# A change to a kernel

A Trainium2 kernel in raw Bass. Each change is traced through the code before it is run; then its result is given, and at the end why.

## The inputs

The reference program's inputs, by name, type and shape:

~~~text
x: float32 [625, 512]
src: int32 [20625]
dst: int32 [20625]
edge_type_4: int32 [20625]
edge_weight: float32 [20625]
L0_gnn_W_self: float32 [512, 512]
L0_gnn_b_self: float32 [512]
L0_gnn_W_rel: float32 [4, 512, 512]
L0_gnn_b_rel: float32 [4, 512]
L0_gnn_ln1_g: float32 [512]
L0_gnn_ln1_b: float32 [512]
L0_gnn_ln2_g: float32 [512]
L0_gnn_ln2_b: float32 [512]
L0_gnn_W_ffn1: float32 [512, 1024]
L0_gnn_b_ffn1: float32 [1024]
L0_gnn_W_ffn2: float32 [1024, 512]
L0_gnn_b_ffn2: float32 [512]
~~~

## The kernel

This version passes the check below. Parts that the changes do not touch are left out, as marked.

~~~python
from contextlib import ExitStack
import concourse.bass as bass
from concourse import mybir
F32 = mybir.dt.float32
F32R = mybir.dt.float32r
F16 = mybir.dt.float16
I32 = mybir.dt.int32
ALU = mybir.AluOpType
ACT = mybir.ActivationFunctionType
AX = mybir.AxisListType
P = 128
EPS = 1e-5
TO_INTEGER = 1.5 * 2.0 ** 23
def gnn_layer(nc, x, src, dst, etype, ew, W_self, b_self, W_rel, b_rel, ln1_g, ln1_b, ln2_g, ln2_b,
              W1, b1, W2, b2, out):
    N, D = x.shape
    E = src.shape[0]
    R = W_rel.shape[0]
    F = W1.shape[1]
    KD = D // P
    KF = F // P
    NT = 5
    TN = N // NT
    TP = TN + TN % 2
    TR = NT * R
    SPANS = [(0, TN - TN % 16), (TN - TN % 16, TN)]
    ROWS_IN = 16 * len(SPANS)
    EK = TN
    ET = E // EK
    EG = 3
    EP = ET // EG
    BW = 25
    HB = TN // BW
    NB = NT * HB
    SL = 8
    GROUPS = [[0, 1, 2], [3, 4]]
    NG = len(GROUPS)
    LG = max(len(blocks) for blocks in GROUPS)
    RATE, LAG, LEAD = 3.75, 6.0, 6.0
    WINDOW = [(max(0, -int((LAG - RATE * j) // 1)), min(BW, int((RATE * j + LEAD) // 1) + 1)) for j in range(SL)]
    WD = max(hi - lo for lo, hi in WINDOW)
    WD += WD % 2
    W0 = [min(lo, BW - WD) for lo, _ in WINDOW]
    R_STEP, KEY0 = 93, 34
    T_STEP = 3 * EK
    assert R_STEP * R <= T_STEP and T_STEP * NT <= 2048 and KEY0 + BW < R_STEP
    assert EK * ET == E and EG * EP == ET and TN * NT == N and BW * HB == TN and TR * BW <= 512
    SUMS = TN + 1
    OW = SUMS
    UC = 1024
    STAGES = 3
    WRING = 3
    RING = 2
    FG = [(0, 3 * TP), (3 * TP, 2 * TP)]
    UB = 6
    WARM = 28
    SUM_ROWS = [0, 32, 64]
    BK = SUM_ROWS[-1] + TR
    base = nc.sbuf_base + (-nc.sbuf_base) % 64
    def sb(name, shape, dt, kb):
        return nc.alloc_sbuf_tensor_at(name, shape, dt, offset=base + int(kb * 1024))
# ... lines 62 to 66 left out
    AT = [[sb("AT0_hi", [P, TR, TN], F32R, 132), sb("AT0_lo", [P, TR, TN], F32R, 142)],
# ... lines 68 to 72 left out
    wp = sb("wp", [P, RING, 2, SL, P], F16, 168)
    keq = sb("keq", [P, RING, SL, TR, WD], F16, 176)
    iota_win = sb("iota_win", [P, SL, TR, WD], F16, 184.75)
    eqp = sb("eqp", [P, SL, P], F16, 189.25)
    fields = sb("fields", [P, 5, ET + SL], F32, 191.25)
# ... lines 78 to 84 left out
    iota_p = sb("iota_p", [P, P], F16, 205)
# ... lines 86 to 89 left out
    TF = sb("TF", [EP, 5, EG * EK], F32, 66)
# ... lines 91 to 101 left out
    x1T_hi = sb("x1T_hi", [P, KD, NT, TP], F32R, 80)
    x1T_lo = sb("x1T_lo", [P, KD, NT, TP], F32R, 90)
# ... lines 104 to 135 left out
    gslot = small[:, 124:129]
    gkey = small[:, 129:130]
# ... lines 138 to 142 left out
    ps = nc.alloc_psum_tensor("ps", [P, 8, 512], F32)
    hT_all = hT[:, :, 0:4 * NT * TN].rearrange("p h (a k c m) -> p h a k c m", a=2, k=2, c=NT)
    ctx = ExitStack()
    with ctx:
        def sem(name):
            return ctx.enter_context(nc.semaphore(name))
# ... lines 149 to 193 left out
        xpad = sem("xpad")
# ... lines 195 to 197 left out
        blk_used = sem("blk_used")
        gen_m = sem("gen_m")
        gen_in = sem("gen_in")
        gen_used = sem("gen_used")
        A_ps = sem("A_ps")
        A_a = sem("A_a")
        A_b = sem("A_b")
        agg_ps = sem("agg_ps")
# ... lines 206 to 228 left out
        block = ctx.enter_context(nc.Block())
# ... lines 230 to 233 left out
        U_SELF = len(units)
# ... lines 235 to 238 left out
        U_REL = len(units)
# ... lines 240 to 245 left out
        NU = len(units)
        def stage_view(u):
            v = stage[u % STAGES][:, :]
            return v if U_REL <= u < U_W1 else v.rearrange("p (k n) -> p k n", k=2)
        def f32(ap):
            return ap.bitcast(F32)
        def group_of(n, g):
            return NG * n + g + 1
        def unit_read(engine, u):
            if u % 2 == 0:
                engine.wait_ge(unit_done, u // 2 + 1)
            elif u < U_SELF:
                engine.wait_ge(self_ps, NT)
            else:
                engine.wait_ge(T_ps, NT * ((u - U_SELF) // 2 + 1))
        def A_banks(g):
            return ps[:, NT:NT + len(GROUPS[g]), :]
        def A_bank(i):
            return ps[:, NT + GROUPS[0 if i in GROUPS[0] else 1].index(i), :]
        def h_bank(c):
            return ps[:, NT + c % 2, :]
        def agg_bank(c):
            return ps[:, c % 2, :]
        DEG, TURN = ps[:, 2, :], ps[:, 3, :]
        FIRSTS, WSUM = ps[:, 7, 0:NB], ps[:, 7, 64:65]
        FIELDS = [ps[0:EK, 7, 0:3 * ET], ps[0:EK, 6, 0:2 * ET]]
        COUNT = ps[:, 7, 504:505]
        def U_bank(i):
            return ps[:, [4, 5, 6, 7, 1, 0][i % UB], :]
        def ybank(c):
            return ps[:, [2, 3, 4][c % 3], :]
        @block.sync
        def _(sp):
            def load_x(c):
                for p0, p1 in SPANS:
                    sp.dma_start(x1[p0:p1, c, :], x[c * TN + p0:c * TN + p1, :]).then_inc(x_in[c], 16)
            def load(u):
                if u >= STAGES:
                    sp.wait_ge(w_lo, u - STAGES + 1)
                sp.dma_start(stage_view(u), units[u][0]).then_inc(stage_in[u % STAGES], 16)
            def sums_by_relation(c):
                sp.wait_ge(A_a, group_of(c, NG - 1))
                sp.wait_ge(A_b, group_of(c, NG - 1))
                if c >= 2:
                    sp.wait_ge(agg_ps, c - 1)
                for row, half in zip(SUM_ROWS, (0, 1, 0)):
                    sp.dma_start(f32(sums[row:row + TR, c % 2, :]),
                                 f32(AT[c % 2][half][SUMS:SUMS + 1, :, :])).then_inc(sums_in[c % 2], 16)
# ... lines 294 to 332 left out
        def _(pool):
            chain = [0]
            def link(ins):
                chain[0] += 1
                ins.then_inc(pchain, 1)
                pool.wait_ge(pchain, chain[0])
# ... lines 339 to 352 left out
            def x_rstd(c0, c1):
                link(g.tensor_scalar(var_e[:, c0:c1], mv[:, c0:c1, 1], EPS, None, ALU.add))
                g.tensor_tensor(rstd[:, c0:c1], var_e[:, c0:c1], mhalf[:, c0:c1], ALU.pow).then_inc(xrstd, 1)
# ... lines 356 to 367 left out
            for c in range(NT):
                pool.wait_ge(ln1_v, c + 1)
                g.tensor_scalar(ve1[0:TN, c:c + 1], mv1[0:TN, c, 1:2], EPS, None, ALU.add).then_inc(ln1_s, 1)
                pool.wait_ge(ln1_s, c + 1)
                g.tensor_tensor(rs1[0:TN, c:c + 1], ve1[0:TN, c:c + 1], mhalf[0:TN, 0:1], ALU.pow).then_inc(ln1_r, 1)
# ... lines 373 to 378 left out
        def _(act):
            a = nc.scalar
            act.dma_start(raw[:, 1, :], dst.rearrange("(p e) -> p e", p=EP)).then_inc(dst_in, 16)
            act.dma_start(raw[:, 3, :], ew.bitcast(I32).rearrange("(p e) -> p e", p=EP)).then_inc(edges_in, 16)
            act.dma_start(raw[:, 0, :], src.rearrange("(p e) -> p e", p=EP)).then_inc(edges_in, 16)
            act.dma_start(raw[:, 2, :], etype.rearrange("(p e) -> p e", p=EP)).then_inc(edges_in, 16)
            def high_part(u):
                act.wait_ge(stage_in[u % STAGES], 16 * (u // STAGES + 1))
                if WRING <= u < U_REL:
                    unit_read(act, u - WRING)
                if u == U_REL:
                    act.wait_ge(blk_used, NB)
                if u == U_W1:
                    act.wait_ge(agg_ps, NT)
                a.copy(units[u][1], stage_view(u)).then_inc(w_hi, 1)
            def h_of(c):
                a.activation(x1[0:TN, c, :], x1[0:TN, c, :], ACT.Relu, scale=rstd[0:TN, c:c + 1],
                             bias=nmr[0:TN, c:c + 1]).then_inc(h_act, 1)
            def hT_high(c):
                act.wait_ge(hT_ps, c + 1)
                a.copy(hT_all[:, :, 0, :, c, :],
                       h_bank(c).rearrange("p (h k m) -> p h k m", h=2, k=2)[:, :, :, 0:TN]).then_inc(hT_a, 1)
            def T_high(r, s):
                act.wait_ge(T_ps, NT * r + s + 1)
                a.copy(T_hi[0:TN, r, s, :], ps[0:TN, s, :]).then_inc(T_a, 1)
            def A_high(n, g):
                act.wait_ge(A_ps, group_of(n, g))
                if n == 1 and g == 0:
                    unit_read(act, U_REL - 2)
                if n >= 2 and g == 0:
                    act.wait_ge(agg_ps, n - 1)
                    act.wait_ge(sums_in[n % 2], 48 * (n // 2))
                i0, nb = GROUPS[g][0], len(GROUPS[g])
                a.copy(AT[n % 2][0][:, :, i0 * BW:(i0 + nb) * BW].rearrange("p q (i d) -> p i q d", i=nb),
                       A_banks(g)[:, :, 0:TR * BW].rearrange("p i (q d) -> p i q d", q=TR)).then_inc(A_a, 1)
            def turn_act(c):
                act.wait_ge(xT_ps, c + 1)
                a.copy(x1T_hi[:, :, c, 0:TN],
                       TURN.rearrange("p (k m) -> p k m", k=KD)[:, :, 0:TN]).then_inc(xT_a, 1)
            act.wait_ge(blk_iotas, 1)
            a.activation(nm1, ones[:, 0:1], ACT.Relu).then_inc(table_in, 1)
            act.wait_ge(dst_in, 16)
            a.copy(TF[:, 4, :], raw[:, 1, :]).then_inc(dsts, 1)
            high_part(0)
            act.wait_ge(xnmr, 1)
            h_of(0)
            h_of(1)
            hT_high(0)
            hT_high(1)
            act.wait_ge(xnmr, 2)
            h_of(2)
            h_of(3)
# ... lines 431 to 486 left out
        def _(dve):
            v = nc.vector
            chain = [0]
            def link(ins):
                chain[0] += 1
                ins.then_inc(dchain, 1)
                dve.wait_ge(dchain, chain[0])
            def low_part(u):
                dve.wait_ge(w_hi, u + 1)
                v.tensor_tensor(units[u][2], stage_view(u), f32(units[u][1]), ALU.subtract).then_inc(w_lo, 1)
            def firsts(n):
                return [dve.value_load(f_i32[0:1, HB * n + i:HB * n + i + 1], min_val=0, max_val=ET)
                        for i in range(HB)]
            def row_stats(c):
                dve.wait_ge(x_in[c], ROWS_IN)
                return v.bn_stats(stats[0:TN, c, :], x1[0:TN, c, :])
            def row_means(c0, c1):
                for c in range(c0, c1):
                    i = v.bn_aggr(mv[0:TN, c, :], stats[0:TN, c, :])
                i.then_inc(xstat, 1)
            def x_nmr(c0, c1):
                v.scalar_tensor_tensor(out=nmr[:, c0:c1], in0=mv[:, c0:c1, 0], scalar=-1.0, in1=rstd[:, c0:c1],
                                       op0=ALU.mult, op1=ALU.mult).then_inc(xnmr, 1)
            def hT_low(c):
                dve.wait_ge(hT_a, c + 1)
                v.tensor_tensor(hT_all[:, :, 1, :, c, :],
                                h_bank(c).rearrange("p (h k m) -> p h k m", h=2, k=2)[:, :, :, 0:TN],
                                f32(hT_all[:, :, 0, :, c, :]), ALU.subtract).then_inc(hT_b, 1)
# ... lines 515 to 549 left out
            link(v.tensor_scalar(scale, scale, 2.0 ** 14, None, ALU.mult))
            v.tensor_scalar(scale.bitcast(I32), scale.bitcast(I32), 0x7F800000, None, ALU.bitwise_and).then_inc(scale_in, 1)
            hT_low(2)
            dve.wait_ge(fcnt, 1)
            v.tensor_copy(f_i32[:, 0:NB], FIRSTS).then_inc(first_in, 1)
            v.tensor_copy(fcol[:, :], FIRSTS).then_inc(first_in, 1)
            hT_low(3)
# ... lines 557 to 563 left out
            v.scalar_tensor_tensor(out=TF[:, 3, :], in0=raw[:, 3, :].bitcast(F32), scalar=scale[0:EP],
                                   in1=TF[:, 2, :], op0=ALU.mult, op1=ALU.subtract).then_inc(efields, 1)
            low_part(1)
            dve.wait_ge(first_in, 1)
# ... lines 568 to 578 left out
            dve.wait_ge(eT, 1)
            for f0, f1 in ((0, 3), (3, 5)):
                i = v.tensor_copy(
                    fields[0:EK, f0:f1, 0:ET].rearrange("e f (p g) -> e f g p", g=EG),
                    FIELDS[f0 // 3].rearrange("e (f g p) -> e f g p", f=f1 - f0, g=EG))
                i.then_inc(turned, 1)
            def build(b):
                if b >= 1:
                    dve.wait_ge(blk_in, b)
                v.tensor_tensor(slot[0:EK, :, :, :],
                                fields[0:EK, 0:4, bass.ds(r[b % HB], SL)].unsqueeze(3).broadcast_to([EK, 4, SL, 2]),
                                key_off[0:EK, b, :].unsqueeze(2).unsqueeze(3).broadcast_to([EK, 4, SL, 2]),
                                ALU.subtract).then_inc(picked, 1)
                def spread(i, n):
                    return slot[0:EK, i, :, :].unsqueeze(2).broadcast_to([EK, SL, n, 2])
                def by_pairs(ap):
                    return ap.rearrange("e s (n z) -> e s n z", z=2)
                dve.wait_ge(picked, b + 1)
                v.tensor_tensor(by_pairs(eqp[0:EK, :, 0:OW]),
                                iota_p[0:EK, 0:OW].rearrange("e (n z) -> e n z", z=2).unsqueeze(1)
                                .broadcast_to([EK, SL, OW // 2, 2]),
                                spread(0, OW // 2), ALU.is_equal).then_inc(eq_in, 1)
                if b >= RING:
                    dve.wait_ge(blk_used, b - RING + 1)
                v.tensor_tensor(by_pairs(keq[0:EK, b % RING, :, :, :].rearrange("e s q d -> e s (q d)")),
                                by_pairs(iota_win[0:EK, :, :, :].rearrange("e s q d -> e s (q d)")),
                                spread(1, TR * WD // 2), ALU.is_equal)
                dve.wait_ge(eq_in, b + 1)
                for part in range(2):
                    i = v.tensor_tensor(by_pairs(wp[0:EK, b % RING, part, :, :]), by_pairs(eqp[0:EK, :, :]),
                                        spread(2 + part, P // 2), ALU.mult)
                i.then_inc(blk_in, 1)
            def gen_keys():
                return keq[:, 0, :, :, :].rearrange("p s q d -> p (s q d)")[:, 0:TR * BW].rearrange(
                    "p (q d) -> p q d", q=TR)
            def general(n, g):
                done = HB * n + GROUPS[g][-1] + 1
                with dve.If(flag > 0):
                    dve.wait_ge(blk_used, done)
                    for i in GROUPS[g]:
                        b = HB * n + i
                        with dve.Fori(0, ET) as t:
                            v.tensor_copy(gslot[0:EK, :], fields[0:EK, :, bass.ds(t, 1)].squeeze(2)).then_inc(gen_m, 1)
                            dve.wait_ge(gen_m, t * 5 + (b * ET * 5 + 1))
                            v.tensor_scalar(gkey[0:EK], gslot[0:EK, 4:5], float(b * BW), -1.0,
                                            ALU.subtract, ALU.max).then_inc(gen_m, 1)
                            dve.wait_ge(gen_m, t * 5 + (b * ET * 5 + 2))
                            v.scalar_tensor_tensor(out=gkey[0:EK], in0=gkey[0:EK], scalar=float(BW),
                                                   in1=gslot[0:EK, 4:5], op0=ALU.min,
                                                   op1=ALU.subtract).then_inc(gen_m, 1)
                            dve.wait_ge(gen_m, t * 5 + (b * ET * 5 + 3))
                            v.scalar_tensor_tensor(out=gkey[0:EK], in0=gkey[0:EK], scalar=float(KEY0),
                                                   in1=gslot[0:EK, 1:2], op0=ALU.add, op1=ALU.add).then_inc(gen_m, 1)
                            v.tensor_scalar(eqp[0:EK, 0, 0:OW], iota_p[0:EK, 0:OW], gslot[0:EK, 0:1], None,
                                            ALU.is_equal).then_inc(gen_m, 1)
                            dve.wait_ge(gen_m, t * 5 + (b * ET * 5 + 5))
                            for part in range(2):
                                v.tensor_scalar(wp[0:EK, 0, part, 0, :], eqp[0:EK, 0, :],
                                                gslot[0:EK, 2 + part:3 + part], None, ALU.mult)
                            v.tensor_scalar(gen_keys()[0:EK, :, 0:WD], iota_win[0:EK, 0, :, :], gkey[0:EK], None,
                                            ALU.is_equal)
                            v.tensor_scalar(gen_keys()[0:EK, :, WD:BW], iota_win[0:EK, SL - 1, :, 2 * WD - BW:WD],
                                            gkey[0:EK], None, ALU.is_equal).then_inc(gen_in, 1)
                            dve.wait_ge(gen_used, t + (b * ET + 1))
            def A_low(n, g):
                dve.wait_ge(A_a, group_of(n, g))
                if n == 1 and g == 0:
                    unit_read(dve, U_REL - 1)
                i0, nb = GROUPS[g][0], len(GROUPS[g])
                cols = slice(i0 * BW, (i0 + nb) * BW)
                hi, lo = AT[n % 2]
                v.tensor_tensor(lo[:, :, cols].rearrange("p q (i d) -> p i q d", i=nb),
                                A_banks(g)[:, :, 0:TR * BW].rearrange("p i (q d) -> p i q d", q=TR),
                                f32(hi[:, :, cols]).rearrange("p q (i d) -> p i q d", i=nb),
                                ALU.subtract).then_inc(A_b, 1)
            def T_low(r, s):
                dve.wait_ge(T_a, NT * r + s + 1)
                v.tensor_tensor(T_lo[0:TN, r, s, :], ps[0:TN, s, :], f32(T_hi[0:TN, r, s, :]),
                                ALU.subtract).then_inc(T_b, 1)
            def self_add(c):
                dve.wait_ge(self_ps, c + 1)
                v.tensor_tensor(x1[0:TN, c, :], ps[0:TN, c, :], x1[0:TN, c, :], ALU.add).then_inc(self_ev, 1)
            def self_bias(c):
                dve.wait_ge(self_ev, c + 1)
                dve.wait_ge(consts_in, 16 * 4)
                link(v.tensor_tensor(x1[0:TN, c, :], x1[0:TN, c, :], bself_bc[0:TN, :], ALU.add))
            def ln1_sum(c):
                dve.wait_ge(deg_ps, c + 1)
                v.tensor_scalar(rdeg[0:TN, c:c + 1], DEG[0:TN, 0:1], scale[0:TN], None, ALU.max).then_inc(deg_m, 1)
                dve.wait_ge(deg_m, c + 1)
                v.reciprocal(rdeg[0:TN, c:c + 1], rdeg[0:TN, c:c + 1]).then_inc(deg_ev, 1)
                dve.wait_ge(agg_ps, c + 1)
                dve.wait_ge(deg_ev, c + 1)
                v.scalar_tensor_tensor(out=x1[0:TN, c, :], in0=agg_bank(c)[0:TN], scalar=rdeg[0:TN, c:c + 1],
                                       in1=x1[0:TN, c, :], op0=ALU.mult, op1=ALU.add).then_inc(agg_ev, 1)
            def ln1_stats(c):
                dve.wait_ge(agg_ev, c + 1)
                v.bn_stats(st1[0:TN], x1[0:TN, c, :]).then_inc(ln1_t, 1)
                dve.wait_ge(ln1_t, c + 1)
                v.bn_aggr(mv1[0:TN, c, :], st1[0:TN]).then_inc(ln1_v, 1)
            def ln1_apply(c):
                row = x1[0:TN, c, :]
                dve.wait_ge(ln1_v, c + 1)
                v.scalar_tensor_tensor(out=row, in0=row, scalar=mv1[0:TN, c, 0:1], in1=g1_bc[0:TN, :],
                                       op0=ALU.subtract, op1=ALU.mult).then_inc(ln1_c, 1)
                dve.wait_ge(ln1_c, c + 1)
                dve.wait_ge(ln1_r, c + 1)
                v.scalar_tensor_tensor(out=row, in0=row, scalar=rs1[0:TN, c:c + 1], in1=b1_bc[0:TN, :],
                                       op0=ALU.mult, op1=ALU.add).then_inc(x1_in, 1)
            def turn_low(c):
                dve.wait_ge(xT_a, c + 1)
                v.tensor_tensor(x1T_lo[:, :, c, 0:TN],
                                TURN.rearrange("p (k m) -> p k m", k=KD)[:, :, 0:TN],
                                f32(x1T_hi[:, :, c, 0:TN]), ALU.subtract).then_inc(xT_b, 1)
            low_part(2)
            self_add(0)
            self_add(1)
            dve.wait_ge(iotas, 1)
            dve.wait_ge(turned, 2)
            build(0)
            for c in range(2, NT):
                self_add(c)
            low_part(3)
            dve.wait_ge(first_in, 2)
            link(v.tensor_tensor(uu[:, :, :], fcol[0:EP, :].unsqueeze(1).broadcast_to([EP, EG, NB]),
                                 negt.unsqueeze(2).broadcast_to([EP, EG, NB]), ALU.add))
# ... lines 705 to 715 left out
                                   op0=ALU.is_gt, op1=ALU.mult)
            v.scalar_tensor_tensor(out=miss[:, 3, :, :], in0=from_min[:, :, :], scalar=float(LAG), in1=ov[:, :, :],
                                   op0=ALU.is_gt, op1=ALU.mult)
            link(v.scalar_tensor_tensor(out=miss[:, 4, :, :], in0=uu[:, :, :], scalar=0.5 - SL, in1=away[:, :, :],
                                        op0=ALU.is_gt, op1=ALU.mult))
            v.tensor_reduce(vsum, miss[:, :, :, :].rearrange("p a g b -> p (a g b)"), AX.X, ALU.add).then_inc(viol, 1)
            build(1)
            dve.wait_ge(vcnt, 1)
            v.tensor_copy(f_i32[:, NB:NB + 1], COUNT).then_inc(regs_in, 1)
            low_part(4)
            dve.wait_ge(brel_hi, 1)
            v.tensor_tensor(brel[SUM_ROWS[2]:BK, :], brel_raw[SUM_ROWS[2]:BK, :], f32(brel[SUM_ROWS[2]:BK, :]),
                            ALU.subtract).then_inc(brel_lo, 1)
            dve.wait_ge(regs_in, 1)
            flag = dve.value_load(f_i32[0:1, NB:NB + 1], min_val=0, max_val=1 << 20)
            for t in range(NT):
                T_low(0, t)
            build(2)
            general(0, 0)
            low_part(5)
            self_bias(0)
            build(3)
            low_part(6)
            A_low(0, 0)
            for t in range(NT):
                T_low(1, t)
            build(4)
            general(0, 1)
            low_part(7)
            self_bias(1)
            self_bias(2)
            r = firsts(1)
            build(5)
            low_part(8)
            A_low(0, 1)
            for t in range(NT):
                T_low(2, t)
            build(6)
            low_part(9)
            self_bias(3)
            build(7)
            general(1, 0)
            build(8)
            self_bias(4)
            for t in range(NT):
                T_low(3, t)
            A_low(1, 0)
            build(9)
            general(1, 1)
            r = firsts(2)
            build(10)
            A_low(1, 1)
            build(11)
            build(12)
            general(2, 0)
            build(13)
            ln1_sum(0)
            A_low(2, 0)
            build(14)
            general(2, 1)
            r = firsts(3)
            build(15)
            A_low(2, 1)
            ln1_stats(0)
            build(16)
            build(17)
            general(3, 0)
            ln1_apply(0)
            build(18)
            ln1_sum(1)
            A_low(3, 0)
            build(19)
            general(3, 1)
            r = firsts(4)
            build(20)
            A_low(3, 1)
            ln1_stats(1)
            build(21)
            turn_low(0)
            build(22)
            general(4, 0)
            build(23)
            f32pad = [f32(t[:, :, :, TN:TP]) for t in (x1T_hi, x1T_lo)]
            v.memset(f32pad[0], 0.0)
            v.memset(f32pad[1], 0.0).then_inc(xpad, 1)
            ln1_sum(2)
            A_low(4, 0)
            build(24)
            general(4, 1)
            ln1_apply(1)
            ln1_stats(2)
            A_low(4, 1)
            ln1_apply(2)
            ln1_sum(3)
            low_part(U_REL)
# ... lines 811 to 817 left out
            def add_late_rows(c):
                dve.wait_ge(late_in, ROWS_IN * NT + 16 * 3)
                dve.wait_ge(xT_ps, c + 1)
                v.tensor_tensor(x_again[0:TN, c, :], x_again[0:TN, c, :], b2_bc[0:TN, :], ALU.add)
                v.tensor_tensor(x1[0:TN, c, :], x1[0:TN, c, :], bf2_bc[0:TN, :], ALU.add).then_inc(x1b, 1)
            ln1_sum(4)
            ln1_stats(4)
# ... lines 825 to 827 left out
            for c0, n in FG:
                for f in range(KF):
# ... lines 830 to 835 left out
                    dve.wait_ge(U_a, i + 1)
                    v.tensor_tensor(ul, u32[:, i % 2, 0:n], f32(uh), ALU.subtract).then_inc(U_b, 1)
                    if 2 <= i <= KF // 2 + 1:
                        low_part(U_W1 + i - 2)
# ... lines 840 to 859 left out
        def _(pe):
            def mm(o, l, r, start, stop=False):
                return nc.tensor.matmul(o, l, r, start=start, stop=stop, skip_group_check=True)
            def turn_h(c):
                pe.wait_ge(h_act, c + 1)
                if c >= 2:
                    pe.wait_ge(hT_b, c - 1)
                for k in range(KD):
                    i = nc.tensor.transpose(h_bank(c)[:, k * P:k * P + TN], x1[0:TN, c, k * P:(k + 1) * P],
                                            ident[0:TN, 0:TN])
                i.then_inc(hT_ps, 1)
# ... lines 871 to 887 left out
            def build(b):
                i = b % HB
                if i in GROUPS[0]:
                    if b >= HB:
                        pe.wait_ge(A_b, group_of(b // HB - 1, NG - 1))
                else:
                    pe.wait_ge(A_b, group_of(b // HB, 0))
                pe.wait_ge(blk_in, b + 1)
                o = A_bank(i)[:, 0:TR * BW].rearrange("p (q d) -> p q d", q=TR)
                for j in range(SL):
                    lo, hi = WINDOW[j]
                    keys = keq[0:EK, b % RING, j, :, lo - W0[j]:hi - W0[j]]
                    for part in range(2):
                        last = mm(o[:, :, lo:hi], wp[0:EK, b % RING, part, j, :], keys, j == 0 and part == 0,
                                  j == SL - 1 and part == 1)
                last.then_inc(blk_used, 1)
            def gen_keys():
                return keq[:, 0, :, :, :].rearrange("p s q d -> p (s q d)")[:, 0:TR * BW].rearrange(
                    "p (q d) -> p q d", q=TR)
            def general_tile(i, start):
                o = A_bank(i)[:, 0:TR * BW].rearrange("p (q d) -> p q d", q=TR)
                mm(o, wp[0:EK, 0, 0, 0, :], gen_keys()[0:EK], start)
                return mm(o, wp[0:EK, 0, 1, 0, :], gen_keys()[0:EK], False)
            def finish_group(n, g):
                with pe.If(flag > 0):
                    for i in GROUPS[g]:
                        b = HB * n + i
                        pe.wait_ge(gen_in, b * ET + 1)
                        general_tile(i, True).then_inc(gen_used, 1)
                        with pe.Fori(1, ET) as t:
                            pe.wait_ge(gen_in, t + (b * ET + 1))
                            general_tile(i, False).then_inc(gen_used, 1)
                mm(A_bank(GROUPS[g][-1])[0:64, 0:2], zeros[:, :], zeros[:, 0:2], False, True).then_inc(A_ps, 1)
            def turn_x1(c):
                pe.wait_ge(x1_in, c + 1)
                if c >= 1:
                    pe.wait_ge(xT_b, c)
                for k in range(KD):
                    i = nc.tensor.transpose(TURN[:, k * P:k * P + TN], x1[0:TN, c, k * P:(k + 1) * P],
                                            ident[0:TN, 0:TN])
                i.then_inc(xT_ps, 1)
            def aggregate_hi(c, pairs):
                o = agg_bank(c)[0:TN]
                for q in pairs:
                    r, s = q // NT, q % NT
                    if q == 0:
                        pe.wait_ge(A_a, group_of(c, NG - 1))
                        if c >= 2:
                            pe.wait_ge(agg_ev, c - 1)
                    if c == 0 and s == 0:
                        pe.wait_ge(T_b, max(NT * (R - 1) + 2, NT * (r + 1)))
                    w = AT[c % 2][0][0:TN, s * R + r, :]
                    mm(o, w, T_hi[0:TN, r, s, :], q == 0)
                    mm(o, w, T_lo[0:TN, r, s, :], False)
            def aggregate_lo(c, pairs):
                o = agg_bank(c)[0:TN]
                for q in pairs:
                    r, s = q // NT, q % NT
                    if q == 0:
                        pe.wait_ge(A_b, group_of(c, NG - 1))
                    i = mm(o, AT[c % 2][1][0:TN, s * R + r, :], T_hi[0:TN, r, s, :], False, q == TR - 1)
                return i
            def biases(c):
                if c == 0:
                    pe.wait_ge(brel_lo, 1)
                pe.wait_ge(sums_in[c % 2], 48 * (c // 2 + 1))
                if c >= 1:
                    pe.wait_ge(deg_ev, c)
                w = sums[0:BK, c % 2, :]
                mm(agg_bank(c)[0:TN], w, brel[0:BK, :], False)
                mm(DEG[0:TN, 0:2], w, sum_ones[0:BK, :], True, True).then_inc(deg_ps, 1)
            def cols_of(t, k, c0, n):
                return t[:, k, :, :].rearrange("p c m -> p (c m)")[:, c0:c0 + n]
# ... lines 961 to 994 left out
            unit_product(1, 4).then_inc(self_ps, 1)
            def relation_half(u):
                for s in range(NT):
                    i = unit_product(u, s)
                    if u % 2:
                        i.then_inc(T_ps, 1)
                if u % 2 == 0:
                    i.then_inc(unit_done, 1)
# ... lines 1003 to 1006 left out
            pe.wait_ge(viol, 1)
            mm(COUNT, ones[0:EP, :], vsum, True, True).then_inc(vcnt, 1)
            relation_half(3)
            build(1)
            relation_half(4)
            pe.wait_ge(regs_in, 1)
            flag = pe.value_load(f_i32[0:1, NB:NB + 1], min_val=0, max_val=1 << 20)
            build(2)
            finish_group(0, 0)
            relation_half(5)
            build(3)
            relation_half(6)
            build(4)
            finish_group(0, 1)
            relation_half(7)
            build(5)
            relation_half(8)
            build(6)
            relation_half(9)
            build(7)
            finish_group(1, 0)
            for c in range(NT):
                n = c + 1
                aggregate_hi(c, range(0, 10))
                if n < NT:
                    build(HB * n + 3)
                aggregate_hi(c, range(10, 14))
                if c == 2:
                    turn_x1(0)
                if c == 4:
                    turn_x1(2)
                if n < NT:
                    build(HB * n + 4)
                    finish_group(n, 1)
                aggregate_hi(c, range(14, TR))
                biases(c)
                if n + 1 < NT:
                    build(HB * (n + 1))
                aggregate_lo(c, range(0, 7))
                if n + 1 < NT:
                    build(HB * (n + 1) + 1)
                aggregate_lo(c, range(7, 14))
                if n + 1 < NT:
                    build(HB * (n + 1) + 2)
                    finish_group(n + 1, 0)
                aggregate_lo(c, range(14, TR)).then_inc(agg_ps, 1)
                if c == 3:
                    turn_x1(1)
            pe.wait_ge(xT_b, 3)
            pe.wait_ge(w_lo, U_W1)
            pe.wait_ge(xpad, 1)
            i = 0
            for g in range(len(FG)):
                c0, n = FG[g]
                if g == 1:
                    pe.wait_ge(xT_b, NT)
                for f in range(KF):
# ... lines 1064 to 1076 left out
                    for k in range(KD):
                        last = mm(o, W1_lo[:, k, f * P:(f + 1) * P], cols_of(x1T_hi, k, c0, n), False, k == KD - 1)
                    last.then_inc(U_ps, 1)
                    i += 1
            pe.wait_ge(w_lo, NU)
            for c in range(NT):
                pe.wait_ge(U_b, KF if c < 3 else 2 * KF)
                if c == 2:
                    pe.wait_ge(U_g, KF + 5)
# ... lines 1086 to 1094 left out
_INS = ["x", "src", "dst", "edge_type_4", "edge_weight", "L0_gnn_W_self", "L0_gnn_b_self", "L0_gnn_W_rel",
        "L0_gnn_b_rel", "L0_gnn_ln1_g", "L0_gnn_ln1_b", "L0_gnn_ln2_g", "L0_gnn_ln2_b", "L0_gnn_W_ffn1",
        "L0_gnn_b_ffn1", "L0_gnn_W_ffn2", "L0_gnn_b_ffn2"]
def kernel(**inputs):
# ... lines 1099 to 1103 left out
    for name in _INS:
        a = np.ascontiguousarray(inputs[name])
        arrays[f"in_{name}"] = a
        args.append(nc.dram_tensor(f"in_{name}", a.shape, mybir.dt.from_np(a.dtype), kind="ExternalInput").ap())
    shape = inputs["x"].shape
    args.append(nc.dram_tensor("out_0", shape, F32, kind="ExternalOutput").ap())
# ... lines 1110 to 1113 left out
~~~

## The check

Each version is built for the chip and then run in the instruction-level simulator with its race detector on. The run must end, and the outputs must be finite and agree with the reference within bounds. A version can fail by a data race, a semaphore race, a deadlock, NaN or inf, wrong values, a read of memory that it has not written, or a refusal by the build. The simulator fills memory that was never written with NaN and refuses most reads of bytes that still belong to an earlier tile. The race detector takes semaphore waits and drains, with what follows from them, as order. Queue order serves between TensorE's matmuls and transposes, except in the row-tile case below; on another engine it does not order a compute instruction's write after an earlier compute instruction's read, whatever the distance. It also counts as data races, when nothing orders them, two engines on one PSUM bank and 32-partition quadrant, reads included; two matmuls from different row tiles of one tiling mode into one bank and quadrant; and two Pool instructions in which different Q7 cores both read or both write the same 16 partitions, the cores being counted from each operand's start partition. A wait on an engine's compute instruction covers its earlier compute instructions. Most reads of SBUF or PSUM bytes last written under another tensor's name are refused, padding included.

## Change 1, to the kernel above

~~~diff
--- before.py
+++ after.py
@@ -258,6 +258,13 @@
                 engine.wait_ge(self_ps, NT)
             else:
                 engine.wait_ge(T_ps, NT * ((u - U_SELF) // 2 + 1))
+        LAST = [blocks[-1] for blocks in GROUPS]
+        def block_used(engine, b):
+            n, i = b // HB, b % HB
+            if i in LAST:
+                engine.wait_ge(A_ps, group_of(n, LAST.index(i)))
+            else:
+                engine.wait_ge(blk_used, (HB - NG) * n + i - len([j for j in LAST if j < i]) + 1)
         def A_banks(g):
             return ps[:, NT:NT + len(GROUPS[g]), :]
         def A_bank(i):
@@ -387,7 +394,7 @@
                 if WRING <= u < U_REL:
                     unit_read(act, u - WRING)
                 if u == U_REL:
-                    act.wait_ge(blk_used, NB)
+                    act.wait_ge(A_ps, NT * NG)
                 if u == U_W1:
                     act.wait_ge(agg_ps, NT)
                 a.copy(units[u][1], stage_view(u)).then_inc(w_hi, 1)
@@ -582,11 +589,11 @@
                     fields[0:EK, f0:f1, 0:ET].rearrange("e f (p g) -> e f g p", g=EG),
                     FIELDS[f0 // 3].rearrange("e (f g p) -> e f g p", f=f1 - f0, g=EG))
                 i.then_inc(turned, 1)
-            def build(b):
+            def build(b, r):
                 if b >= 1:
                     dve.wait_ge(blk_in, b)
                 v.tensor_tensor(slot[0:EK, :, :, :],
-                                fields[0:EK, 0:4, bass.ds(r[b % HB], SL)].unsqueeze(3).broadcast_to([EK, 4, SL, 2]),
+                                fields[0:EK, 0:4, bass.ds(r, SL)].unsqueeze(3).broadcast_to([EK, 4, SL, 2]),
                                 key_off[0:EK, b, :].unsqueeze(2).unsqueeze(3).broadcast_to([EK, 4, SL, 2]),
                                 ALU.subtract).then_inc(picked, 1)
                 def spread(i, n):
@@ -599,7 +606,7 @@
                                 .broadcast_to([EK, SL, OW // 2, 2]),
                                 spread(0, OW // 2), ALU.is_equal).then_inc(eq_in, 1)
                 if b >= RING:
-                    dve.wait_ge(blk_used, b - RING + 1)
+                    block_used(dve, b - RING)
                 v.tensor_tensor(by_pairs(keq[0:EK, b % RING, :, :, :].rearrange("e s q d -> e s (q d)")),
                                 by_pairs(iota_win[0:EK, :, :, :].rearrange("e s q d -> e s (q d)")),
                                 spread(1, TR * WD // 2), ALU.is_equal)
@@ -612,34 +619,31 @@
                 return keq[:, 0, :, :, :].rearrange("p s q d -> p (s q d)")[:, 0:TR * BW].rearrange(
                     "p (q d) -> p q d", q=TR)
             def general(n, g):
-                done = HB * n + GROUPS[g][-1] + 1
-                with dve.If(flag > 0):
-                    dve.wait_ge(blk_used, done)
-                    for i in GROUPS[g]:
-                        b = HB * n + i
-                        with dve.Fori(0, ET) as t:
-                            v.tensor_copy(gslot[0:EK, :], fields[0:EK, :, bass.ds(t, 1)].squeeze(2)).then_inc(gen_m, 1)
-                            dve.wait_ge(gen_m, t * 5 + (b * ET * 5 + 1))
-                            v.tensor_scalar(gkey[0:EK], gslot[0:EK, 4:5], float(b * BW), -1.0,
-                                            ALU.subtract, ALU.max).then_inc(gen_m, 1)
-                            dve.wait_ge(gen_m, t * 5 + (b * ET * 5 + 2))
-                            v.scalar_tensor_tensor(out=gkey[0:EK], in0=gkey[0:EK], scalar=float(BW),
-                                                   in1=gslot[0:EK, 4:5], op0=ALU.min,
-                                                   op1=ALU.subtract).then_inc(gen_m, 1)
-                            dve.wait_ge(gen_m, t * 5 + (b * ET * 5 + 3))
-                            v.scalar_tensor_tensor(out=gkey[0:EK], in0=gkey[0:EK], scalar=float(KEY0),
-                                                   in1=gslot[0:EK, 1:2], op0=ALU.add, op1=ALU.add).then_inc(gen_m, 1)
-                            v.tensor_scalar(eqp[0:EK, 0, 0:OW], iota_p[0:EK, 0:OW], gslot[0:EK, 0:1], None,
-                                            ALU.is_equal).then_inc(gen_m, 1)
-                            dve.wait_ge(gen_m, t * 5 + (b * ET * 5 + 5))
-                            for part in range(2):
-                                v.tensor_scalar(wp[0:EK, 0, part, 0, :], eqp[0:EK, 0, :],
-                                                gslot[0:EK, 2 + part:3 + part], None, ALU.mult)
-                            v.tensor_scalar(gen_keys()[0:EK, :, 0:WD], iota_win[0:EK, 0, :, :], gkey[0:EK], None,
-                                            ALU.is_equal)
-                            v.tensor_scalar(gen_keys()[0:EK, :, WD:BW], iota_win[0:EK, SL - 1, :, 2 * WD - BW:WD],
-                                            gkey[0:EK], None, ALU.is_equal).then_inc(gen_in, 1)
-                            dve.wait_ge(gen_used, t + (b * ET + 1))
+                for i in GROUPS[g]:
+                    b = HB * n + i
+                    with dve.Fori(0, ET) as t:
+                        v.tensor_copy(gslot[0:EK, :], fields[0:EK, :, bass.ds(t, 1)].squeeze(2)).then_inc(gen_m, 1)
+                        dve.wait_ge(gen_m, t * 5 + (b * ET * 5 + 1))
+                        v.tensor_scalar(gkey[0:EK], gslot[0:EK, 4:5], float(b * BW), -1.0,
+                                        ALU.subtract, ALU.max).then_inc(gen_m, 1)
+                        dve.wait_ge(gen_m, t * 5 + (b * ET * 5 + 2))
+                        v.scalar_tensor_tensor(out=gkey[0:EK], in0=gkey[0:EK], scalar=float(BW),
+                                               in1=gslot[0:EK, 4:5], op0=ALU.min,
+                                               op1=ALU.subtract).then_inc(gen_m, 1)
+                        dve.wait_ge(gen_m, t * 5 + (b * ET * 5 + 3))
+                        v.scalar_tensor_tensor(out=gkey[0:EK], in0=gkey[0:EK], scalar=float(KEY0),
+                                               in1=gslot[0:EK, 1:2], op0=ALU.add, op1=ALU.add).then_inc(gen_m, 1)
+                        v.tensor_scalar(eqp[0:EK, 0, 0:OW], iota_p[0:EK, 0:OW], gslot[0:EK, 0:1], None,
+                                        ALU.is_equal).then_inc(gen_m, 1)
+                        dve.wait_ge(gen_m, t * 5 + (b * ET * 5 + 5))
+                        for part in range(2):
+                            v.tensor_scalar(wp[0:EK, 0, part, 0, :], eqp[0:EK, 0, :],
+                                            gslot[0:EK, 2 + part:3 + part], None, ALU.mult)
+                        v.tensor_scalar(gen_keys()[0:EK, :, 0:WD], iota_win[0:EK, 0, :, :], gkey[0:EK], None,
+                                        ALU.is_equal)
+                        v.tensor_scalar(gen_keys()[0:EK, :, WD:BW], iota_win[0:EK, SL - 1, :, 2 * WD - BW:WD],
+                                        gkey[0:EK], None, ALU.is_equal).then_inc(gen_in, 1)
+                        dve.wait_ge(gen_used, t + (b * ET + 1))
             def A_low(n, g):
                 dve.wait_ge(A_a, group_of(n, g))
                 if n == 1 and g == 0:
@@ -695,7 +699,7 @@
             self_add(1)
             dve.wait_ge(iotas, 1)
             dve.wait_ge(turned, 2)
-            build(0)
+            build(0, r[0])
             for c in range(2, NT):
                 self_add(c)
             low_part(3)
@@ -719,7 +723,7 @@
             link(v.scalar_tensor_tensor(out=miss[:, 4, :, :], in0=uu[:, :, :], scalar=0.5 - SL, in1=away[:, :, :],
                                         op0=ALU.is_gt, op1=ALU.mult))
             v.tensor_reduce(vsum, miss[:, :, :, :].rearrange("p a g b -> p (a g b)"), AX.X, ALU.add).then_inc(viol, 1)
-            build(1)
+            build(1, r[1])
             dve.wait_ge(vcnt, 1)
             v.tensor_copy(f_i32[:, NB:NB + 1], COUNT).then_inc(regs_in, 1)
             low_part(4)
@@ -728,80 +732,88 @@
                             ALU.subtract).then_inc(brel_lo, 1)
             dve.wait_ge(regs_in, 1)
             flag = dve.value_load(f_i32[0:1, NB:NB + 1], min_val=0, max_val=1 << 20)
-            for t in range(NT):
-                T_low(0, t)
-            build(2)
-            general(0, 0)
-            low_part(5)
-            self_bias(0)
-            build(3)
-            low_part(6)
-            A_low(0, 0)
-            for t in range(NT):
-                T_low(1, t)
-            build(4)
-            general(0, 1)
-            low_part(7)
-            self_bias(1)
-            self_bias(2)
-            r = firsts(1)
-            build(5)
-            low_part(8)
-            A_low(0, 1)
-            for t in range(NT):
-                T_low(2, t)
-            build(6)
-            low_part(9)
-            self_bias(3)
-            build(7)
-            general(1, 0)
-            build(8)
-            self_bias(4)
-            for t in range(NT):
-                T_low(3, t)
-            A_low(1, 0)
-            build(9)
-            general(1, 1)
-            r = firsts(2)
-            build(10)
-            A_low(1, 1)
-            build(11)
-            build(12)
-            general(2, 0)
-            build(13)
-            ln1_sum(0)
-            A_low(2, 0)
-            build(14)
-            general(2, 1)
-            r = firsts(3)
-            build(15)
-            A_low(2, 1)
-            ln1_stats(0)
-            build(16)
-            build(17)
-            general(3, 0)
-            ln1_apply(0)
-            build(18)
-            ln1_sum(1)
-            A_low(3, 0)
-            build(19)
-            general(3, 1)
-            r = firsts(4)
-            build(20)
-            A_low(3, 1)
-            ln1_stats(1)
-            build(21)
-            turn_low(0)
-            build(22)
-            general(4, 0)
-            build(23)
-            f32pad = [f32(t[:, :, :, TN:TP]) for t in (x1T_hi, x1T_lo)]
-            v.memset(f32pad[0], 0.0)
-            v.memset(f32pad[1], 0.0).then_inc(xpad, 1)
-            ln1_sum(2)
-            A_low(4, 0)
-            build(24)
-            general(4, 1)
+            first = [r]
+            def stages(general_path):
+                def blocks_of(n):
+                    if not general_path:
+                        first[0] = firsts(n)
+                def block(b):
+                    n, i = b // HB, b % HB
+                    if not general_path:
+                        build(b, first[0][i])
+                    elif i in LAST:
+                        general(n, LAST.index(i))
+                for t in range(NT):
+                    T_low(0, t)
+                block(2)
+                low_part(5)
+                self_bias(0)
+                block(3)
+                low_part(6)
+                A_low(0, 0)
+                for t in range(NT):
+                    T_low(1, t)
+                block(4)
+                low_part(7)
+                self_bias(1)
+                self_bias(2)
+                blocks_of(1)
+                block(5)
+                low_part(8)
+                A_low(0, 1)
+                for t in range(NT):
+                    T_low(2, t)
+                block(6)
+                low_part(9)
+                self_bias(3)
+                block(7)
+                block(8)
+                self_bias(4)
+                for t in range(NT):
+                    T_low(3, t)
+                A_low(1, 0)
+                block(9)
+                blocks_of(2)
+                block(10)
+                A_low(1, 1)
+                block(11)
+                block(12)
+                block(13)
+                ln1_sum(0)
+                A_low(2, 0)
+                block(14)
+                blocks_of(3)
+                block(15)
+                A_low(2, 1)
+                ln1_stats(0)
+                block(16)
+                block(17)
+                ln1_apply(0)
+                block(18)
+                ln1_sum(1)
+                A_low(3, 0)
+                block(19)
+                blocks_of(4)
+                block(20)
+                A_low(3, 1)
+                ln1_stats(1)
+                block(21)
+                turn_low(0)
+                block(22)
+                block(23)
+                f32pad = [f32(t[:, :, :, TN:TP]) for t in (x1T_hi, x1T_lo)]
+                v.memset(f32pad[0], 0.0)
+                v.memset(f32pad[1], 0.0).then_inc(xpad, 1)
+                ln1_sum(2)
+                A_low(4, 0)
+                block(24)
+            links = chain[0]
+            with dve.If(flag > 0):
+                block_used(dve, 1)
+                stages(True)
+            chain[0] = links
+            with dve.Else():
+                stages(False)
             ln1_apply(1)
             ln1_stats(2)
             A_low(4, 1)
@@ -900,7 +912,10 @@
                     for part in range(2):
                         last = mm(o[:, :, lo:hi], wp[0:EK, b % RING, part, j, :], keys, j == 0 and part == 0,
                                   j == SL - 1 and part == 1)
-                last.then_inc(blk_used, 1)
+                if i in LAST:
+                    last.then_inc(A_ps, 1)
+                else:
+                    last.then_inc(blk_used, 1)
             def gen_keys():
                 return keq[:, 0, :, :, :].rearrange("p s q d -> p (s q d)")[:, 0:TR * BW].rearrange(
                     "p (q d) -> p q d", q=TR)
@@ -908,15 +923,16 @@
                 o = A_bank(i)[:, 0:TR * BW].rearrange("p (q d) -> p q d", q=TR)
                 mm(o, wp[0:EK, 0, 0, 0, :], gen_keys()[0:EK], start)
                 return mm(o, wp[0:EK, 0, 1, 0, :], gen_keys()[0:EK], False)
-            def finish_group(n, g):
-                with pe.If(flag > 0):
-                    for i in GROUPS[g]:
-                        b = HB * n + i
-                        pe.wait_ge(gen_in, b * ET + 1)
-                        general_tile(i, True).then_inc(gen_used, 1)
-                        with pe.Fori(1, ET) as t:
-                            pe.wait_ge(gen_in, t + (b * ET + 1))
-                            general_tile(i, False).then_inc(gen_used, 1)
+            def general(n, g):
+                if (n, g) == (0, 1) or n >= 1:
+                    pe.wait_ge(A_b, group_of(n, g) - 1)
+                for i in GROUPS[g]:
+                    b = HB * n + i
+                    pe.wait_ge(gen_in, b * ET + 1)
+                    general_tile(i, True).then_inc(gen_used, 1)
+                    with pe.Fori(1, ET) as t:
+                        pe.wait_ge(gen_in, t + (b * ET + 1))
+                        general_tile(i, False).then_inc(gen_used, 1)
                 mm(A_bank(GROUPS[g][-1])[0:64, 0:2], zeros[:, :], zeros[:, 0:2], False, True).then_inc(A_ps, 1)
             def turn_x1(c):
                 pe.wait_ge(x1_in, c + 1)
@@ -1011,47 +1027,53 @@
             relation_half(4)
             pe.wait_ge(regs_in, 1)
             flag = pe.value_load(f_i32[0:1, NB:NB + 1], min_val=0, max_val=1 << 20)
-            build(2)
-            finish_group(0, 0)
-            relation_half(5)
-            build(3)
-            relation_half(6)
-            build(4)
-            finish_group(0, 1)
-            relation_half(7)
-            build(5)
-            relation_half(8)
-            build(6)
-            relation_half(9)
-            build(7)
-            finish_group(1, 0)
-            for c in range(NT):
-                n = c + 1
-                aggregate_hi(c, range(0, 10))
-                if n < NT:
-                    build(HB * n + 3)
-                aggregate_hi(c, range(10, 14))
-                if c == 2:
-                    turn_x1(0)
-                if c == 4:
-                    turn_x1(2)
-                if n < NT:
-                    build(HB * n + 4)
-                    finish_group(n, 1)
-                aggregate_hi(c, range(14, TR))
-                biases(c)
-                if n + 1 < NT:
-                    build(HB * (n + 1))
-                aggregate_lo(c, range(0, 7))
-                if n + 1 < NT:
-                    build(HB * (n + 1) + 1)
-                aggregate_lo(c, range(7, 14))
-                if n + 1 < NT:
-                    build(HB * (n + 1) + 2)
-                    finish_group(n + 1, 0)
-                aggregate_lo(c, range(14, TR)).then_inc(agg_ps, 1)
-                if c == 3:
-                    turn_x1(1)
+            def stages(general_path):
+                def block(b):
+                    n, i = b // HB, b % HB
+                    if not general_path:
+                        build(b)
+                    elif i in LAST:
+                        general(n, LAST.index(i))
+                block(2)
+                relation_half(5)
+                block(3)
+                relation_half(6)
+                block(4)
+                relation_half(7)
+                block(5)
+                relation_half(8)
+                block(6)
+                relation_half(9)
+                block(7)
+                for c in range(NT):
+                    n = c + 1
+                    aggregate_hi(c, range(0, 10))
+                    if n < NT:
+                        block(HB * n + 3)
+                    aggregate_hi(c, range(10, 14))
+                    if c == 2:
+                        turn_x1(0)
+                    if c == 4:
+                        turn_x1(2)
+                    if n < NT:
+                        block(HB * n + 4)
+                    aggregate_hi(c, range(14, TR))
+                    biases(c)
+                    if n + 1 < NT:
+                        block(HB * (n + 1))
+                    aggregate_lo(c, range(0, 7))
+                    if n + 1 < NT:
+                        block(HB * (n + 1) + 1)
+                    aggregate_lo(c, range(7, 14))
+                    if n + 1 < NT:
+                        block(HB * (n + 1) + 2)
+                    aggregate_lo(c, range(14, TR)).then_inc(agg_ps, 1)
+                    if c == 3:
+                        turn_x1(1)
+            with pe.If(flag > 0):
+                stages(True)
+            with pe.Else():
+                stages(False)
             pe.wait_ge(xT_b, 3)
             pe.wait_ge(w_lo, U_W1)
             pe.wait_ge(xpad, 1)
~~~

### Trace

1. The diff, hunk by hunk.
 - Adds `LAST = [blocks[-1] for blocks in GROUPS]` = [2, 4] and `block_used`, over A_ps and blk_used.
 - ACT's wait before unit U_REL changes from `blk_used, NB` to `A_ps, NT * NG`.
 - DVE `build(b, r)` takes one register. Its ring wait becomes `block_used(dve, b - RING)`.
 - DVE `general` loses its own `If` and its blk_used wait; the body is re-indented.
 - DVE `build(0)` and `build(1)` pass r[0] and r[1].
 - DVE's stretch from T_low(0, ·) to block 24 becomes `stages(path)`, emitted under `If` and again under `Else`, with `chain[0]` restored between them.
 - PE `build` increments A_ps for blocks 2 and 4 of each stage, and blk_used for the others.
 - PE `finish_group` becomes `general`, with an A_b wait. Its zero matmul now runs only on that path.
 - PE's stretch from block 2 to the end of the c loop is emitted twice in the same way.

2. Constants: NT = 5, GROUPS covers blocks 0..4, so HB = 5, TN = 125, NB = 25, NG = 2, R = 4 and TR = 20. `group_of(n, g)` = 2n + g + 1.

3. Are the counts in `block_used` exact? On the fast path PE's blk_used increments come from blocks 0, 1, 3, 5, 6, 8, ... The formula is 3n + i − |{j in LAST, j < i}| + 1. It gives 1 for b=0, 2 for b=1, 3 − 1 + 1 = 3 for b=3, 4 for b=5, and 12 + 3 = 15 for b=23. These match the increments. A_ps is 1 after b=2, 2 after b=4, 3 after b=7 and 10 after b=24. The DVE waits are: build(2) blk_used ≥ 1, build(3) ≥ 2, build(4) A_ps ≥ 1, build(5) blk_used ≥ 3, build(6) A_ps ≥ 2, build(24) (b=22) A_ps ≥ 9. Each names exactly the block whose ring slot is reused.

4. Can two increments meet one of these waits? PE alone increments blk_used and A_ps. The Trainium skill (tensor engine page) states that matmuls start and complete in program order, so the counts are ordered.

5. Does A_ps still cover all banks of a group once `mm(A_bank(GROUPS[g][-1])[0:64, 0:2], zeros...` is gone from the fast path? It stood directly after build(2), build(4), build(7) and so on, and added zeros. Now `last` of that same block carries the increment, with `stop` true at j = 7, part = 1. Earlier blocks of the group completed before it, so A_high reads finished banks. The sums do not change.

6. ACT's U_REL wait: A_ps = 10 comes after block 24 on the fast path and after general(4, 1) on the other. Both leave no later PE read of wp or keq. DVE's reads of iota_win, eqp and fields precede the blk_in or gen_in that PE waited for. Closed by `act.wait_ge(A_ps, NT * NG)`.

7. Fast-path order on DVE: with the general calls struck out, the old and new sequences agree: T_low(0), 2, low_part(5), self_bias(0), 3, low_part(6), A_low(0,0), T_low(1), 4, ..., 22, 23, memsets, ln1_sum(2), A_low(4,0), 24, then ln1_apply(1) outside. PE also agrees: 2, rh5, 3, rh6, 4, rh7, 5, rh8, 6, rh9, 7, then the loop. A cycle?
 - build(3) on PE waits A_b ≥ 1. A_low(0,0) stands after DVE build(3) and needs A_ps 1 from block 2, which PE has issued.
 - DVE build(12) waits for block 10 (blk_used 7), issued by PE in c = 0 before block 11.
 - DVE ln1_sum(2) waits agg_ps 3. PE reaches it after block 22, which needs only blk_in 23 and A_b 8, both earlier on DVE.
 No cycle appears.

8. Does DVE's `first` pick the right registers? `first = [r]` holds stage 0's registers; blocks 2..4 use first[0][2..4]. `blocks_of(1)` stands before block 5, `blocks_of(2)` before 10, 3 before 15 and 4 before 20. The general emission leaves `first` alone, so the Else emission still starts from r.

9. The `link` chain: the five self_bias calls each add 1. After the If emission chain[0] = links + 5. `chain[0] = links` resets it, and Else ends at links + 5 as well. Only one branch executes, so dchain agrees with later links on either path. Without the reset Else would hang; the line is there.

10. General path, entry: both engines have finished blocks 0 and 1. `block_used(dve, 1)` waits blk_used ≥ 2, so PE has read wp and keq slot 0, and it waited blk_in 2, so DVE's reads of eqp are past too. Thus the first gen write of eqp or wp[.., 0] is ordered. gen_m counts: copy 1, key 2, 3, 4, eqp 5 per t; base b·ET·5 runs over b = 0, 1, 2, 3, ... without gaps, since general(0,0) takes 0..2, general(0,1) takes 3, 4, general(1,0) takes 5..7. gen_used follows likewise.

11. General path, banks: PE general(0, 0) has no A_b wait. Banks 5 and 6 were only written by builds 0 and 1 on PE. Bank 7's COUNT was read by DVE before regs_in, which PE waited for. general(0,1) waits A_b ≥ 1, reusing banks 5 and 6 after A_low(0,0). general(1,0) waits 2, general(1,1) waits 3, general(4,1) waits 9. A_low follows A_high through A_a, so both readers are done. `pe.wait_ge(A_b, group_of(n, g) - 1)` closes it.

12. General path, lost blk_in waits: do the aggregates depend on them? aggregate_hi(0) waits T_b 17 at r = 0, which covers T_low(3,0) and T_low(3,1) in banks 0 and 1. T_b 20 at q = 15 precedes biases(0) in bank 2. Later stages use agg_ev and deg_ev. turn_x1 waits x1_in and xT_b. None leans on blk_in.

13. General path, cycles: DVE's general(1,1) follows T_low(3) and A_low(1,0); PE reaches it after T_b 17. general(2,0) comes after A_low(1,1). ln1_sum(0) needs agg_ps 1, which PE gives after general(2,0); DVE did that at block 12. PE turn_x1(1) waits for ln1_apply(1), which DVE runs after its stages; DVE's last need there is general(4,1), at c = 3 before that turn. A_b 9 for it comes from A_low(4,0), after agg_ps 3. It proceeds.

14. Names: the inner `block` shadows `nc.Block() as block` only inside `stages`. `stages` assigns `f32pad` locally; the printed lines show no later use.

15. Double emission of `unit_product`, whose body is left out: any Python-side state in it would matter only for the second emission. The printed helpers keep none except `chain` and `first`, which are handled. The form of `pe.Else()` and `dve.Else()` is the builder's affair and is not judged.

16. Weighing. No fault is found on either path. The riskiest new access is build(4)'s write of keq and wp slot 0 after block 2, now gated by A_ps; `engine.wait_ge(A_ps, group_of(n, LAST.index(i)))` with value 1 closes it. The remaining risk sits in unseen lines that may still count blk_used and in emitting stateful helpers twice. The forecast is a pass.

Verdict before the run: it passes the check (chance of passing: 78 in 100).

### Result

The version passed the check. It also gave the right result on a Trainium2 chip.

## Why change 1 passed

A near version deadlocked:

~~~text
DeadlockException: Deadlock detected!
simulate(): machine quiescent with 17 timeline(s) still parked — deadlock:
  core 0 I-157: parked on SemWait { wait: SyncWait { sync_type: semaphore, id: 141, ant_name: Some("w_lo"), wait_mode: sem_ge_imm, wait_value: Some(7), wait_reg: None }, receive_overhead_ns: 0 }
  core 0 I-1799: parked on SemWait { wait: SyncWait { sync_type: semaphore, id: 120, ant_name: Some("dchain"), wait_mode: sem_ge_imm, wait_value: Some(24), wait_reg: None }, receive_overhead_ns: 11 }
[cut]
~~~

From that version to this one:

~~~diff
--- before.py
+++ after.py
@@ -808,7 +808,9 @@
                 A_low(4, 0)
                 block(24)
+            links = chain[0]
             with dve.If(flag > 0):
                 block_used(dve, 1)
                 stages(True)
+            chain[0] = links
             with dve.Else():
                 stages(False)
~~~

The easiest place to break is the Python counter behind DVE's `link`. `chain[0]` advances as code is emitted, while `dchain` advances only for instructions that run. `stages` is now emitted under both `If` and `Else`, and each emission holds five `self_bias` calls, each with one `link`. `chain[0] = links` makes the Else waits start from the count that the semaphore really has there. This rule comes from the code.

The near version lacks `links = chain[0]` and the reset, so the first Else link asks for five increments that the skipped branch never made. Its message shows a wait for `dchain` at 24. That is likely `self_bias(0)` in the Else branch: links would be 18, the semaphore would stop at 19, and the passing version would wait for 19.

The other printed wait fits. `low_part(6)`, which brings `w_lo` to 7, stands after `self_bias(0)` and block 3, so `w_lo` stays at 6. The waiter is likely SP's `load(9)`, since `u - STAGES + 1` is 7. In the kernel before the change the stretch was emitted once, with no links inside its conditionals, so the count stayed true.

The split of counts also holds: `block_used` names exactly the block that last used each ring slot.

The trace in hindsight. The forecast was right. Step 9 decided it: it counted five links, quoted the reset and said that Else would hang without it, as the near version did.

Step 11 is false in "Banks 5 and 6 were only written by builds 0 and 1 on PE". `h_bank` is `ps[:, NT + c % 2, :]`, banks 5 and 6, and `FIELDS[1]` lies in bank 6. The printed DVE reads of these, `hT_low` and the `turned` copies, precede `build(0)`, whose `blk_in` PE awaits.

Step 15 rested on the left-out `unit_product` and the builder's Else form; the pass settles both for this build. Whether the general path ran is not shown.

To carry over. When one stretch of code is emitted under both If and Else, check that every Python counter feeding semaphore waits is restored before the second emission, and that both branches leave it equal.
